# A change to a kernel

A Trainium2 kernel in raw Bass. Each change is traced through the code before it is run; then its result is given, and at the end why.

## The inputs

From the reference program:

~~~python
kernel_name = 'mk_lm_tower_d1_tok_ids768_r4_644d17'
~~~

The reference program's inputs, by name, type and shape:

~~~text
x: int32 [32, 256]
L0_tok_embedding: float32 [8000, 192]
L0_tok_pos_enc: float32 [256, 192]
L0_tok_ln_g: float32 [4, 192]
L0_tok_ln_b: float32 [4, 192]
L0_tok_Win: float32 [4, 384, 192]
L0_tok_b_in: float32 [4, 384]
L0_tok_convw: float32 [4, 192, 4]
L0_tok_convb: float32 [4, 192]
L0_tok_Wd: float32 [4, 192, 192]
L0_tok_bd: float32 [4, 192]
L0_tok_WB: float32 [4, 192, 192]
L0_tok_bB: float32 [4, 192]
L0_tok_WC: float32 [4, 192, 192]
L0_tok_bC: float32 [4, 192]
L0_tok_Wout: float32 [4, 192, 192]
L0_tok_bout: float32 [4, 192]
L0_attn_wq: float32 [192, 192]
L0_attn_bq: float32 [192]
L0_attn_wk: float32 [192, 192]
L0_attn_bk: float32 [192]
L0_attn_wv: float32 [192, 192]
L0_attn_bv: float32 [192]
L0_attn_wo: float32 [192, 192]
L0_attn_bo: float32 [192]
L0_ffn_weight_t: int8 [192, 192]
L0_ffn_bias: float32 [192]
~~~

## The kernel

This version passes the check below. Parts that the changes do not touch are left out, as marked.

~~~python
from contextlib import ExitStack
import numpy as np
import concourse.bass as bass
from concourse import mybir
F32 = mybir.dt.float32
I32 = mybir.dt.int32
U32 = mybir.dt.uint32
BF16 = mybir.dt.bfloat16
ALU = mybir.AluOpType
ACT = mybir.ActivationFunctionType
AX = mybir.AxisListType.X
P = 128
D = 192
HI, LO = 128, 64
S = 256
# ... lines 16 to 18 left out
UV_H, UV_L, UV_V, UV_COLS = 0, 128, 256, 384
# ... lines 20 to 30 left out
def wait(eng, sem, value):
    if isinstance(value, int) and value <= 0:
        return
    eng.wait_ge(sem, value)
def build(nc, tokens, embedding, pos_enc, w_uv_d, w_z_d, w_o_d, gain_d, vec_d, bout, w_qkv_d, b_qkv_d, w_out_d,
          b_out_d, w_ffn_d, b_ffn_d, rope_d, out):
    L = w_uv_d.shape[1]
# ... lines 38 to 42 left out
    with ExitStack() as ctx:
# ... lines 44 to 47 left out
        def sem(name):
            return ctx.enter_context(nc.semaphore(name))
# ... lines 50 to 57 left out
        w_qkv = sb("w_qkv", [P, 3, 3 * D], F32R)
        w_qkv_rest = sb("w_qkv_rest", [P, 2, 3 * D], F32R)
        b_qkv = sb("b_qkv", [P, 3 * D])
        w_out = sb("w_out", [P, 2, D])
        b_out = sb("b_out", [P, D])
        w_ffn_words = sb("w_ffn_words", [P, 2, D // 4], I32)
        w_ffn = sb("w_ffn", [P, 2, D], BF16)
        b_ffn = sb("b_ffn", [P, D])
        rope = sb("rope", [P, 2, 2, 2, R])
        identb = sb("identb", [P, P], BF16)
        identr = sb("identr", [P, P], F32R)
        tok_i = sb("tok_i", [NT, P], I32)
        tok_f = sb("tok_f", [NT, P])
        tok_n = sb("tok_n", [NT, P])
        idx = sb("idx", [P, NT + CT], I32)
        idx4 = sb("idx4", [P, FIRST, CT], I32)
        rows_memory = ctx.enter_context(ExitStack())
        emb = rows_memory.enter_context(nc.sbuf_tensor("emb", [P, FIRST, CT * D], F32))
        raw_qkv = emb[:, 0:3, 0:3 * D]
        layers_memory = ctx.enter_context(ExitStack())
        def sa(name, shape, dt=F32):
            return layers_memory.enter_context(nc.sbuf_tensor(name, shape, dt))
        raw_uv = sa("raw_uv", [P, 3, UV_COLS])
        raw_z = sa("raw_z", [P, 2, Z_COLS])
        gain_rows = sa("gain_rows", [P, 2, P])
        sums = sa("sums", [P, 2, UV_COLS])
        sums_low = sa("sums_low", [LO, 2, UV_COLS])
        w_uv = sa("w_uv", [P, 2, 3, UV_COLS], F32R)
# ... lines 86 to 91 stand in the diff
        ucr_l = sa("ucr_l", [P, 2, 2 * S], F32R)
        ucr_r = sa("ucr_r", [P, 2, 2 * S], F32R)
        w_o = sa("w_o", [P, L, 2, D])
        stats = sa("stats", [P, CT, 6])
        mv = sa("mv", [P, CT, 2])
        lnt = sa("lnt", [P, 3, CT])
        rstd = sa("rstd", [P, 2, CT])
        u_h = sa("u_h", [P, 2, S + 3])
        u_l = sa("u_l", [P, S + 3])
        uc_h = sa("uc_h", [P, 2, 2, S])
        uc_l = sa("uc_l", [P, 2, S])
        sv_h = sa("sv_h", [P, 2, 2 * S])
        sv_l = sa("sv_l", [P, 2, S])
        dc_h = sa("dc_h", [P, 2, 2, S])
        dc_l = sa("dc_l", [P, 2, S])
        inp_h = sa("inp_h", [P, 2, S])
        inp_l = sa("inp_l", [P, S])
        hs_h = sa("hs_h", [P, 2, S])
        hs_l = sa("hs_l", [P, S])
        cb_l = sa("cb_l", [P, 2, S])
        hc_h = sa("hc_h", [P, 2 * S])
        hc_l = sa("hc_l", [P, S])
        ysb = sa("ysb", [P, 2, CT])
        layers_memory.close()
        rows_memory.close()
        xs1 = sb("xs1", [P, 2, 2, 2 * D], F32R)
        h1_t = sb("h1_t", [P, 2, 3, P], F32R)
        st2 = sb("st2", [P, 4, 6])
# ... lines 120 to 141 left out
        (B_UH, B_ZH, B_BH, B_BL, B_VH, B_UVL, B_ZCL, B_CH) = [banks[i // 2][:, i % 2, :] for i in range(8)]
        B_T = (B_BH, B_BL, B_CH)
        B_O = (B_UH, B_ZH)
# ... lines 145 to 151 left out
        s_nbd = sem("s_nbd")
        s_tokstep = sem("s_tokstep")
        s_tokT = sem("s_tokT")
        s_idx = sem("s_idx")
        s_idx4 = sem("s_idx4")
        s_emb = [sem(f"s_emb{k}") for k in range(FIRST)]
        s_pos = sem("s_pos")
        s_wo = sem("s_wo")
        s_layer = [sem(f"s_layer{l}") for l in range(L)]
        gain_spread = sem("gain_spread")
        sums_step = sem("sums_step")
        sums_ready = sem("sums_ready")
        means_done = sem("means_done")
        w_centred = sem("w_centred")
        w_biased = sem("w_biased")
        w_rounded = sem("w_rounded")
        w_split = sem("w_split")
        mean_spread = sem("mean_spread")
        qkv_means = sem("qkv_means")
        qkv_centred = sem("qkv_centred")
        qkv_rounded = sem("qkv_rounded")
        qkv_split = sem("qkv_split")
        x_loaded = sem("x_loaded")
        stats_done = sem("stats_done")
        var_ready = sem("var_ready")
        ln_step = sem("ln_step")
        rstd_ready = sem("rstd_ready")
        xs_rounded = sem("xs_rounded")
# ... lines 180 to 185 stand in the diff
        u_saved = sem("u_saved")
        tap_first_h = sem("tap_first_h")
        tap_first_l = sem("tap_first_l")
        taps = sem("taps")
        uc_rounded = sem("uc_rounded")
        uc_ready = sem("uc_ready")
        sv_l_ready = sem("sv_l_ready")
        sv_ready = sem("sv_ready")
        z_low = sem("z_low")
        bc_low = sem("bc_low")
        zh_done = sem("zh_done")
        z_done = sem("z_done")
        dh_ready = sem("dh_ready")
        decay_ready = sem("decay_ready")
        b_done = sem("b_done")
        c_done = sem("c_done")
        inp_step = sem("inp_step")
        scan_step = sem("scan_step")
        hc_step = sem("hc_step")
        o_done = sem("o_done")
        y_copied = sem("y_copied")
        x_biased = sem("x_biased")
        x_updated = sem("x_updated")
        s_out = [sem(f"s_out{k}") for k in range(2)]
        s_w2 = sem("s_w2")
        s_const = sem("s_const")
        s_identb = sem("s_identb")
        mt_placed = [sem(f"mt_placed{k}") for k in range(2)]
# ... lines 214 to 221 left out
        def half(b):
            return slice(b * LO, (b + 1) * LO)
# ... lines 224 to 251 left out
        def prepared(l, k, place):
            return l + 1 if k == place + (PREP_LATER if l == 0 else 0) and l + 1 < L else None
        SEQ = NT // 2
        LEAD2 = 10
        EARLY = 2
        def steps2(eng, step):
            for m in range(EARLY, LEAD2):
                step(lambda lag, m=m: m if lag is None else seq(m - lag))
            with eng.Fori(0, (SEQ - LEAD2) // 2) as j:
                for s in range(2):
                    step(lambda lag, s=s, j=j: LEAD2 + s + 2 * j if lag is None else (
                        LEAD2 + s - lag + 2 * j, (LEAD2 + s - lag) % 2))
            for m in range(SEQ, SEQ + 7):
                step(lambda lag, m=m: m if lag is None else seq(m - lag))
        def seq(n):
            return (n, n % 2) if 0 <= n < SEQ else None
        def rows_of(n, k):
            return bass.ds((2 * n + k) * D, D)
        B_W, B_S, B_ST, B_OT, B_OT2 = (B_VH, B_UVL), (B_BH, B_BL), (B_UH, B_ZH), B_ZCL, B_CH
        B_SS, B_SST = banks[1][:], banks[0][:]
        B_H1, B_H2, B_MT, B_QK, B_OR, B_V, B_OTT, B_FF, B_WO = (
            B_W[1], B_W[0], B_W[0], (B_W[0], B_W[1]), (B_W[1], B_W[0]), B_W[0], B_W[1], B_W[1], B_W[1])
        B_HEADS = [B_W[k] for k in (0, 1, 0, 1, 0, 0)]
        B_XT = B_OT2[:, S:2 * S]
        block = ctx.enter_context(nc.Block())
        @block.sync
        def _(sp):
            sp.dma_start(tok_i[:], tokens).then_inc(s_tok, 16)
            sp.dma_start(pos[:], pos_enc.rearrange("(h p) d -> p h d", p=P)).then_inc(s_pos, 16)
# ... lines 281 to 287 stand in the diff
            for n in range(2):
                sp.wait_ge(s_emb[n], 16 * CT)
            sp.dma_start(w_o[:], w_o_d).then_inc(s_wo, 16)
            for i in range(L):
                sp.dma_start(bo_row[:, i, :], bout[i:i + 1, :].broadcast_to([P, D])).then_inc(s_wo, 16)
            sp.wait_ge(x_loaded, 6)
            for k, (lo, hi) in enumerate(((0, P), (P, D))):
                sp.dma_start(w_out[0:hi - lo, k, :], w_out_d[lo:hi]).then_inc(s_w2, 16)
                sp.dma_start(w_ffn_words[0:hi - lo, k, :], w_ffn_d[lo:hi]).then_inc(s_w2, 16)
            sp.dma_start(b_qkv[:], b_qkv_d.broadcast_to([P, 3 * D])).then_inc(s_w2, 16)
            sp.dma_start(b_out[:], b_out_d.broadcast_to([P, D])).then_inc(s_w2, 16)
            sp.dma_start(b_ffn[:], b_ffn_d.broadcast_to([P, D])).then_inc(s_w2, 16)
            sp.dma_start(rope[:], rope_d).then_inc(s_w2, 16)
            for l in range(1, L):
                layer_loads(l)
                if l == 1:
                    sp.wait_ge(x_loaded, NCH)
                    sp.dma_start(raw_qkv, w_qkv_d).then_inc(s_w2, 16)
            def step(at):
                it = at(3)
                if it is not None:
                    n, s = it
                    wait(sp, mt_saved, n + 1)
                    for j in range(2):
                        sp.dma_start(q_t[HS * j + AUG:HS * j + AUG + 1, s, :, :].bitcast(F32),
                                     mx_t[j * H // 2:(j + 1) * H // 2, s, :].bitcast(F32)).then_inc(mt_placed[s], 16)
                it = at(7)
                if it is not None:
                    n, s = it
                    wait(sp, y_ready, n + 1)
                    sp.dma_start(out.rearrange("b (k p) d -> b p k d", p=P)[n], y_out[:, s]).then_inc(s_out[s], 16)
            steps2(sp, step)
            for s in range(2):
                sp.wait_ge(s_out[s], 16 * SEQ // 2)
# ... lines 322 to 324 left out
        def _(pool):
# ... lines 326 to 332 left out
                if not isinstance(n, int) or n >= FIRST:
                    wait(pool, x_loaded, n - 1)
                    wait(pool, s_idx4, n)
                nc.gpsimd.tensor_copy(idx4[:, e, :], idx[:, bass.ds(c * CT, CT)]).then_inc(s_idx4, 1)
            def gather(n, c, s):
                e = n if isinstance(n, int) and n < FIRST else s
                for k in range(CT):
                    nc.gpsimd.indirect_dma_start(
                        out=emb[:, e, k * D:(k + 1) * D], out_offset=None, in_=embedding,
                        in_offset=bass.IndirectOffsetOnAxis(ap=idx4[:, e, k:k + 1], axis=0)).then_inc(s_emb[e], 16)
            pool.wait_ge(s_idx, 2)
            for n in range(FIRST):
                index(n, n, n % 2)
            for n in range(FIRST):
                wait(pool, s_idx4, n + 1)
                gather(n, n, n % 2)
                if n == 1:
                    for k, value in enumerate((EPS, -0.5, 1.5)):
                        nc.gpsimd.memset(const[:, k, :], value).then_inc(s_zero, 1)
                    pool.wait_ge(s_zero, 3)
            def place(n, c, s):
                wait(pool, x_loaded, n)
                wait(pool, s_emb[s], 8 * CT * (n - s))
                nc.gpsimd.tensor_tensor(
                    x[:, bass.ds(c * CT * D, CT * D)].rearrange("p (b h d) -> p b (h d)", b=2, h=2),
                    emb[:, s, :].rearrange("p (b h d) -> p b (h d)", b=2, h=2),
                    pos[:].rearrange("p h d -> p (h d)")[:, None, :].broadcast_to([P, 2, 2 * D]),
                    ALU.add).then_inc(x_loaded, 1)
# ... lines 361 to 369 stand in the diff
            def weight_sums(l):
                pool.wait_ge(means_done, l)
                pool.wait_ge(s_layer[l], W_LAYER)
                for j in range(2):
                    nc.gpsimd.tensor_tensor(sums[:, j, :], raw_uv[:, 0, :],
                                            gain[:, l, 0, j:j + 1].broadcast_to([P, UV_COLS]), ALU.mult
                                            ).then_inc(sums_step, 1)
                    nc.gpsimd.tensor_tensor(sums_low[:, j, :], raw_uv[0:LO, 1, :],
                                            gain[0:LO, l, 1, j:j + 1].broadcast_to([LO, UV_COLS]), ALU.mult
                                            ).then_inc(sums_step, 1)
                for j in range(2):
                    pool.wait_ge(sums_step, 4 * (l - 1) + 2 * (j + 1))
                    nc.gpsimd.tensor_tensor(sums[0:LO, j, :], sums[0:LO, j, :], sums_low[:, j, :], ALU.add
                                            ).then_inc(sums_ready, 1)
            LN = 6
            def inverse_deviation(it):
                if it is None:
                    return
                n, l, c, s = it
                ve, y, a = lnt[:, 0, :], lnt[:, 1, :], lnt[:, 2, :]
                wait(pool, var_ready, n + 1)
                wait(pool, xs_ready, n - 1)
                nc.gpsimd.tensor_tensor(ve, mv[:, :, 1], const[:, 0, :], ALU.add).then_inc(ln_step, 1)
                wait(pool, ln_step, LN * n + 1)
                nc.gpsimd.tensor_tensor(y, ve, const[:, 1, :], ALU.pow).then_inc(ln_step, 1)
                wait(pool, ln_step, LN * n + 2)
                nc.gpsimd.tensor_tensor(a, y, y, ALU.mult).then_inc(ln_step, 1)
                wait(pool, ln_step, LN * n + 3)
# ... lines 398 to 415 left out
            def attention_constants():
                pool.wait_ge(uh_done, ITEMS)
# ... lines 418 to 470 left out
            def low_parts(s, t):
                for o, at_ in ((0, DH), (1, 2 * DH)):
                    last = nc.gpsimd.tensor_tensor(
                        parts[:, s, t, o, :, at_:at_ + DH],
                        qk_rows[:, s, t, o * D:(o + 1) * D].rearrange("p (h d) -> p h d", d=DH),
                        parts[:, s, t, o, :, 0:DH].bitcast(F32), ALU.subtract)
# ... lines 477 to 542 left out
                it = at(6)
                if it is not None:
                    n, s = it
                    wait(pool, xn2_ready, n + 1)
                    add_rows(n, b_ffn, x2_biased)
            steps2(pool, step2)
        @block.tensor
        def _(pe):
            pe.wait_ge(s_ident, 2)
            pe.wait_ge(s_tokstep, 4)
            nc.tensor.transpose(B_ZH[:, 0:NT], tok_n[:], ident[0:NT, 0:NT]).then_inc(s_tokT, 1)
            pe.wait_ge(s_ones, 1)
            pe.wait_ge(s_identr, 1)
            def means(l):
                pe.wait_ge(s_layer[l], W_LAYER)
                pe.wait_ge(gain_spread, 2)
                nc.tensor.matmul(B_VH[:, 0:UV_COLS], gain_rows[:, 0, :], raw_uv[:, 0, :], start=True, stop=False)
                nc.tensor.matmul(B_VH[:, 0:UV_COLS], gain_rows[0:LO, 1, :], raw_uv[0:LO, 1, :], start=False, stop=True)
                for g in range(3):
                    c = slice(g * P, (g + 1) * P)
                    o = B_VH[:, UV_COLS + g:UV_COLS + g + 1]
                    nc.tensor.matmul(o, raw_uv[:, 0, c], gain[:, l, 0, 1:2], start=True, stop=False)
                    last = nc.tensor.matmul(o, raw_uv[0:LO, 1, c], gain[0:LO, l, 1, 1:2], start=False, stop=True)
                last.then_inc(means_done, 1)
            def means_of_sums(l):
                pe.wait_ge(mean_spread, 1)
                pe.wait_ge(sums_ready, 2 * l)
                nc.tensor.matmul(B_ZCL[:, 0:UV_COLS], gain_rows[:, 0, :], sums[:, 0, :], start=True, stop=True)
                for g in range(3):
# ... lines 572 to 584 stand in the diff
                          (w_z_rest[:, w_s, 0, c], ucr_h))
                for k, (w, r) in enumerate(passes):
                    done = nc.tensor.matmul(out, w, r[:, s, q], start=first and k == 0,
                                            stop=last and k == len(passes) - 1, skip_group_check=True)
                return done
            def low_pass(l, col, s, b, out, first, last):
                c, w_s = slice(col, col + HI), l % 2
                return nc.tensor.matmul(out, w_z_rest[half(b), w_s, 1, c], ucr_l[half(b), s, b * S:(b + 1) * S],
                                        start=first, stop=last, skip_group_check=True)
            BOTH = slice(0, 2 * S)
            def seq_of(bank, b):
                return bank[:, b * S:(b + 1) * S]
            def uv(it):
                if it is None:
# ... lines 599 to 612 stand in the diff
                n, l, c, s = it
                wait(pe, uc_ready, n + 1)
                wait(pe, x_updated, n - 1)
                wait(pe, decay_ready, n)
                if centred is not None:
                    pe.wait_ge(w_centred, 3 * (centred + 1))
                    pe.wait_ge(w_biased, 2 * centred + 1)
                low_pass(l, Z_H, s, 0, seq_of(B_ZH, 0), True, False).then_inc(z_low, 1)
                low_pass(l, Z_LC, s, 1, seq_of(B_ZCL, 1), True, False).then_inc(z_low, 1)
                full_passes(l, Z_H, s, BOTH, B_ZH[:], False, False)
                wait(pe, z_low, 2 * (n + 1))
                low_pass(l, Z_H, s, 1, seq_of(B_ZH, 1), False, True).then_inc(zh_done, 1)
                low_pass(l, Z_LC, s, 0, seq_of(B_ZCL, 0), False, False)
                full_passes(l, Z_LC, s, BOTH, B_ZCL[:], False, True).then_inc(z_done, 1)
            def transposes(it):
                if it is None:
                    return
                n, l, c, s = it
                wait(pe, xs_ready, n + 1)
                wait(pe, inp_step, 2 * (n - 2))
                for g in range(3):
                    if g == 2:
                        wait(pe, hc_step, 2 * (n - 2) - 1)
                    for k in range(CT):
                        last = nc.tensor.transpose(B_T[g][:, k * P:(k + 1) * P].bitcast(F32R),
                                                   xs[:, k, g * P:(g + 1) * P], identr[:])
                last.then_inc(t_done, 1)
            def rows(it):
# ... lines 641 to 651 left out
                def high(k):
                    return slice(k * P, (k + 1) * P)
                def low(k):
                    return slice((k % 2) * P, (k % 2 + 1) * P)
                for k in range(CT):
                    if k == 2:
                        wait(pe, dh_ready, ahead(n, 2))
                    nc.tensor.matmul(out(k, False), sv_h[:, s, high(k)], w_o[:, l, 0, :], start=(k % 2 == 0), stop=False,
                                     skip_group_check=True)
                wait(pe, hc_step, 2 * (n + 1))
                for k in range(CT):
                    nc.tensor.matmul(out(k, True), hc_h[:, high(k)], ones[:, 0:1], start=False, stop=False,
                                     skip_group_check=True)
                for k in (0, 2, 1, 3):
                    nc.tensor.matmul(out(k, False), sv_l[half(k // 2), s, low(k)], w_o[half(k // 2), l, 1, :],
                                     start=False, stop=True, skip_group_check=True)
                for k in (0, 2, 1, 3):
                    last = nc.tensor.matmul(out(k, True), hc_l[half(k // 2), low(k)], ones[half(k // 2), 0:1],
                                            start=False, stop=True, skip_group_check=True)
                last.then_inc(o_done, 1)
            def b_c(it):
# ... lines 673 to 675 left out
                wait(pe, ht_ready, ahead(n, 3))
# ... lines 677 to 682 left out
                for b in range(2):
                    full_passes(l, B_LOW[b], s, slice(b * S, (b + 1) * S), B_BL[:, 0:S], False, False)
# ... lines 685 to 696 left out
            def rows_turned(src, dst, idn):
                for k in range(2):
                    nc.tensor.transpose(dst[:, k * P:(k + 1) * P], src[:, k, 0:HI], idn)
                for k in range(2):
                    last = nc.tensor.transpose(dst[0:LO, S + k * P:S + (k + 1) * P], src[:, k, HI:D], idn)
                return last
            def both_rows_times(turned, w, cols, dst):
                for k in range(2):
                    nc.tensor.matmul(dst[:, k * D:(k + 1) * D], turned[:, k * P:(k + 1) * P], w[:, 0, cols],
                                     start=(k == 0), stop=False, skip_group_check=True)
                for k in range(2):
                    last = nc.tensor.matmul(dst[:, k * D:(k + 1) * D], turned[0:LO, S + k * P:S + (k + 1) * P],
                                            w[0:LO, 1, cols], start=False, stop=True, skip_group_check=True)
# ... lines 710 to 721 left out
            def scores(it, g):
# ... lines 723 to 727 left out
                for t in range(2):
                    for j in range(2):
                        q = slice(HS * j, HS * j + HS)
# ... lines 731 to 733 left out
            def scores_t(it, g):
# ... lines 735 to 739 left out
                for t in range(2):
                    for j in range(2):
                        q = slice(HS * j, HS * j + HS)
# ... lines 743 to 745 left out
            def values(it, p):
# ... lines 747 to 754 left out
                for t in range(2):
                    for h in range(4):
                        last = nc.tensor.matmul(bank[32 * h:32 * h + 32, c:c + S], v_aug[:, s, t, 4 * p + h, :],
                                                probs[:, (s + p) % 2, h // 2,
                                                      (2 * (h % 2) + t) * S:(2 * (h % 2) + t + 1) * S],
                                                start=(t == 0), stop=(t == 1), skip_group_check=True)
# ... lines 761 to 779 left out
            def qkv_product(t_, cols, dst):
                passes = ((0, w_qkv[:, 0, cols]), (1, w_qkv[:, 1, cols]), (2, w_qkv[:, 2, cols]),
                          (0, w_qkv_rest[:, 0, cols]), (1, w_qkv_rest[:, 1, cols]))
                for k, (g_, w) in enumerate(passes):
                    last = nc.tensor.matmul(dst, h1_t[:, t_, g_, :], w, start=(k == 0), stop=(k == len(passes) - 1))
                return last
            def project_qk(it, t):
# ... lines 787 to 790 left out
                qkv_product(t, slice(0, 2 * D), B_QK[t][:, 0:2 * D]).then_inc(qk_done, 1)
            def project_v(it):
# ... lines 793 to 795 left out
                for t in range(2):
                    last = qkv_product(t, slice(2 * D, 3 * D), B_V[:, t * D:(t + 1) * D])
# ... lines 798 to 813 left out
            def project_o(it):
# ... lines 815 to 818 left out
                both_rows_times(or_t, w_out, slice(0, D), B_WO).then_inc(wo_done, 1)
# ... lines 820 to 825 left out
            def feed_forward(it):
# ... lines 827 to 830 left out
                both_rows_times(xq_t, w_ffn, slice(0, D), B_FF).then_inc(ff_done, 1)
# ... lines 832 to 835 left out
            def step(at, l, k):
                first = l == L and k == 2
# ... lines 838 to 842 left out
                if first:
# ... lines 844 to 848 left out
                if first:
                    project_qk(seq(0), 0)
                b_c(at(3))
                if first:
# ... lines 853 to 927 left out
        def _(act):
            act.wait_ge(s_ident, 2)
            act.activation(identr[:], ident[:], ACT.Identity).then_inc(s_identr, 1)
# ... lines 931 to 933 left out
            def round_weights(l):
# ... lines 935 to 937 left out
                for k in range(2):
                    act.activation(w_z[:, s, k, :], raw_z[:, k, :], ACT.Identity).then_inc(w_rounded, 1)
                act.wait_ge(w_centred, 3 * (l + 1))
                for k in range(3):
                    act.activation(w_uv[:, s, k, :], raw_uv[:, k, :], ACT.Identity).then_inc(w_rounded, 1)
            def v(l, part, which):
                return vec[:, l, part, which:which + 1]
            def save_u(it, part):
# ... lines 946 to 948 left out
                if part:
                    wait(act, ul_done, n + 1)
                    wait(act, taps, 6 * n)
                    for b in range(2):
                        last = act.activation(u_l[half(b), 3:3 + S], B_UVL[0:LO, b * S:(b + 1) * S], ACT.Identity,
                                              bias=v(l, 1, V_BU)[0:LO])
                    last.then_inc(u_saved, 1)
                else:
                    wait(act, uh_done, n + 1)
                    wait(act, taps, 6 * n - 1)
                    act.activation(u_h[:, :, 3:3 + S], B_UH[:].rearrange("p (b t) -> p b t", b=2), ACT.Identity,
                                   bias=v(l, 0, V_BU)).then_inc(u_saved, 1)
            def first_tap(it, part):
# ... lines 962 to 964 left out
                if part:
                    wait(act, uc_ready, n - 1)
                    wait(act, inp_step, 2 * (n - 1))
                    for b in range(2):
                        last = act.activation(uc_l[half(b), s], B_UVL[0:LO, b * S:(b + 1) * S], ACT.Identity,
                                              scale=v(l, 1, V_W3)[0:LO], bias=v(l, 1, V_CB)[0:LO])
                    last.then_inc(tap_first_l, 1)
                else:
                    act.activation(uc_h[:, s], B_UH[:].rearrange("p (b t) -> p b t", b=2), ACT.Identity,
                                   scale=v(l, 0, V_W3), bias=v(l, 0, V_CB)).then_inc(tap_first_h, 1)
            def decay(it):
                if it is None:
                    return
                n, l, c, s = it
                wait(act, zh_done, n + 1)
                wait(act, scan_step, 2 * (n - 1))
                act.activation(dc_h[:, s], B_ZH[:].rearrange("p (b t) -> p b t", b=2), ACT.Sigmoid, scale=-1.0,
                               bias=v(l, 0, V_BD)).then_inc(dh_ready, 1)
                wait(act, z_done, n + 1)
                for b in range(2):
                    act.activation(dc_l[half(b), s], B_ZCL[0:LO, b * S:(b + 1) * S], ACT.Sigmoid, scale=-1.0,
                                   bias=v(l, 1, V_BD)[0:LO])
                wait(act, hc_step, 2 * (n - 1))
                for b in range(2):
                    last = act.activation(cb_l[half(b), s], B_ZCL[LO:P, b * S:(b + 1) * S], ACT.Identity,
                                          bias=v(l, 1, V_BC)[LO:P])
                last.then_inc(decay_ready, 1)
            def save_turned(it):
                if it is None:
                    return
                n, l, c, s = it
                wait(act, t_done, n + 1)
                wait(act, uh_done, n)
# ... lines 998 to 1003 stand in the diff
                n, l, c, s = it
                wait(act, rstd_ready, n + 1)
                wait(act, t_done, n)
                for k in range(CT):
                    last = act.activation(xs[:, k, 0:D], x[:, tile_of(c, k)], ACT.Identity, scale=rstd[:, s, k:k + 1])
                last.then_inc(xs_rounded, 1)
            def round_uc(it):
                if it is None:
                    return
                n, l, c, s = it
                wait(act, taps, 6 * n + 5)
                wait(act, c_done, n - 1)
                for b in range(2):
                    last = act.activation(ucr_l[half(b), s, b * S:(b + 1) * S], uc_l[half(b), s], ACT.Identity)
                last.then_inc(uc_rounded, 1)
                wait(act, taps, 6 * n + 6)
                act.activation(ucr_h[:, s, :], uc_h[:, s].rearrange("p b t -> p (b t)"), ACT.Identity
                               ).then_inc(uc_rounded, 1)
            def gates(it):
                if it is None:
                    return
                n, l, c, s = it
                wait(act, uv_done, n + 1)
                wait(act, o_done, n - 1)
                for b in range(2):
                    last = act.activation(sv_l[half(b), s, :], B_UVL[LO:P, b * S:(b + 1) * S], ACT.Sigmoid,
                                          bias=v(l, 1, V_BV)[LO:P])
                last.then_inc(sv_l_ready, 1)
                act.activation(sv_h[:, s, :], B_VH[:], ACT.Sigmoid, bias=v(l, 0, V_BV)).then_inc(sv_ready, 1)
            round_weights(0)
            def turned(src, dst, t_sem, n, done):
                wait(act, t_sem, n + 1)
                act.activation(dst[:, 0:S], src[:, 0:S], ACT.Identity)
                act.activation(dst[0:LO, S:2 * S], src[0:LO, S:2 * S], ACT.Identity).then_inc(done, 1)
            def save_x1(n, second):
                wait(act, t1_done, 2 * n + (2 if second else 1))
                parts_ = h1_t[:].rearrange("p t g r -> p (t g r)")
                act.activation(parts_[:, 4 * P:6 * P] if second else parts_[:, 0:4 * P],
                               B_H2[:, S:2 * S] if second else B_H1[:], ACT.Identity).then_inc(h1_ready, 1)
# ... lines 1043 to 1050 left out
            def save_heads(it, g):
# ... lines 1052 to 1056 left out
                act.activation(q_t[:, s, g, :], B_HEADS[g][:, 0:S], ACT.Identity)
                act.activation(k_t[:, s, g, :], B_HEADS[g][:, S:2 * S], ACT.Identity).then_inc(tr_saved, 1)
            def high_parts(it, t):
# ... lines 1060 to 1062 left out
                wait(act, roped, 4 * n + 2 * t + 2)
                wait(act, tr_done, 6 * (n - 1))
                for o, at_ in ((0, (0, 2 * DH)), (1, (0, DH))):
                    for a_ in at_:
                        last = act.activation(parts[:, s, t, o, :, a_:a_ + DH],
                                              qk_rows[:, s, t, o * D:(o + 1) * D].rearrange("p (h d) -> p h d", d=DH),
                                              ACT.Identity)
                last.then_inc(hi_ready, 1)
            def save_max(it):
                if it is None:
                    return
                n, s = it
                wait(act, mt_done, n + 1)
                wait(act, mt_placed[s], 16 * (n - s))
                act.activation(mx_t[:, s, :], B_MT[0:H, 0:S], ACT.Identity, scale=-1.0).then_inc(mt_saved, 1)
            def save_o(it):
                if it is None:
                    return
                n, s = it
                wait(act, av_done, 3 * (n + 1))
                act.activation(o_t[:, 0:2 * S], B_OT[:], ACT.Identity)
                act.activation(o_t[:, 2 * S:3 * S], B_OT2[:, 0:S], ACT.Identity).then_inc(ot_saved, 1)
            def step(at, l, k):
                save_u(at(2), 1)
                first_tap(at(2), 1)
                save_u(at(2), 0)
                first_tap(at(2), 0)
                decay(at(3))
                save_turned(at(1))
# ... lines 1092 to 1097 stand in the diff
                    act.wait_ge(qkv_centred, 6)
                    for p in range(3):
                        act.activation(w_qkv[:, p, :], raw_qkv[:, p, :], ACT.Identity).then_inc(qkv_rounded, 1)
                if l == L and k == 0:
                    act.wait_ge(s_w2, W2_ALL)
                    act.activation(w_ffn[:, 0, :], w_ffn_words[:, 0, :].bitcast(I8), ACT.Identity)
                    act.activation(w_ffn[0:LO, 1, :], w_ffn_words[0:LO, 1, :].bitcast(I8), ACT.Identity)
                    act.activation(identb[:], ident[:], ACT.Identity).then_inc(s_identb, 1)
                elif l == L and k == 2:
                    save_x1(0, False)
                    save_x1(0, True)
                    act.wait_ge(s_const, 6)
                    high_parts(seq(0), 0)
                    high_parts(seq(0), 1)
            steps(act, step)
            def step2(at):
                early = isinstance(at(None), int) and at(None) == EARLY
                if early:
                    act.wait_ge(v_done, 1)
                    save_x1(1, False)
                elif isinstance(at(None), int) and at(None) == EARLY + 2:
                    act.wait_ge(x_updated, ITEMS)
                for g in range(6):
                    if g == 1:
                        if at(1) is not None:
                            save_x1(at(1)[0], True)
                        save_max(at(3))
                    if g == 4 and at(5) is not None:
                        turned(B_OTT, or_t, ott_done, at(5)[0], ott_saved)
# ... lines 1127 to 1140 left out
        def _(dve):
# ... lines 1142 to 1152 left out
            dve.wait_ge(s_tokT, 1)
            nc.vector.tensor_copy(idx[:, 0:NT], B_ZH[:, 0:NT]).then_inc(s_idx, 1)
            dve.wait_ge(s_w, 32)
            nc.vector.tensor_scalar(vec[:, :, :, V_BD], vec[:, :, :, V_BD], -1.0, None, ALU.mult).then_inc(s_nbd, 1)
            def v(l, part, which):
                return vec[:, l, part, which:which + 1]
            def spread_gain():
                for k in range(2):
                    nc.vector.tensor_scalar(gain_rows[:, k, :], gain[:, 0, k, 0:1].broadcast_to([P, P]), 1.0 / D, None,
                                            ALU.mult).then_inc(gain_spread, 1)
            def centre_weights(l):
                dve.wait_ge(means_done, l + 1)
                bank = B_VH if l == 0 else B_ZCL
                for k in range(3):
                    nc.vector.scalar_tensor_tensor(out=raw_uv[:, k, :], in0=raw_uv[:, k, :], scalar=gain[:, l, k, 0:1],
                                                   in1=bank[:, 0:UV_COLS], op0=ALU.mult,
                                                   op1=ALU.subtract).then_inc(w_centred, 1)
                whole, low, high = slice(0, P), slice(0, LO), slice(LO, P)
                for part, which, rows, g in ((0, V_BU, whole, 0), (1, V_BU, low, 1), (1, V_BV, high, 1),
                                             (0, V_BV, whole, 2)):
                    b = v(l, part, which)[rows]
                    last = nc.vector.tensor_tensor(b, b, bank[rows, UV_COLS + g:UV_COLS + g + 1], ALU.add)
                last.then_inc(w_biased, 1)
                dve.wait_ge(w_biased, 2 * l + 1)
                for part, rows in ((0, whole), (1, low)):
                    b = v(l, part, V_CB)[rows]
                    last = nc.vector.scalar_tensor_tensor(out=b, in0=v(l, part, V_BU)[rows], scalar=v(l, part, V_W3)[rows],
                                                          in1=b, op0=ALU.mult, op1=ALU.add)
# ... lines 1181 to 1189 stand in the diff
            def centre_qkv(part):
                lo, hi = QKV_COLS[part]
                dve.wait_ge(qkv_means, part + 1)
                for p in range(3):
                    nc.vector.tensor_tensor(raw_qkv[:, p, lo:hi], raw_qkv[:, p, lo:hi], B_ZCL[:, 0:hi - lo],
                                            ALU.subtract).then_inc(qkv_centred, 1)
            def split_qkv():
                dve.wait_ge(qkv_rounded, 3)
                for p in range(2):
                    nc.vector.tensor_tensor(w_qkv_rest[:, p, :], raw_qkv[:, p, :], w_qkv[:, p, :].bitcast(F32),
                                            ALU.subtract).then_inc(qkv_split, 1)
            def place(n):
                wait(dve, x_loaded, n)
                dve.wait_ge(s_emb[n], 16 * CT)
                nc.vector.tensor_tensor(
                    x[:, n * CT * D:(n + 1) * CT * D].rearrange("p (b h d) -> p b (h d)", b=2, h=2),
                    emb[:, n, :].rearrange("p (b h d) -> p b (h d)", b=2, h=2),
                    pos[:].rearrange("p h d -> p (h d)")[:, None, :].broadcast_to([P, 2, 2 * D]),
                    ALU.add).then_inc(x_loaded, 1)
            def rows_there(it):
                if it is None:
                    return
                n, l, c, s = it
                wait(dve, x_loaded, n + 1 if l == 0 else 0)
                wait(dve, x_updated, n - NCH + 1 if l > 0 else 0)
                wait(dve, var_ready, n)
            def statistics(it):
                if it is None:
# ... lines 1218 to 1235 left out
            def rest_of_rows(it):
# ... lines 1237 to 1240 left out
                for k in range(CT):
                    last = nc.vector.scalar_tensor_tensor(out=xs[:, k, D:2 * D], in0=x[:, tile_of(c, k)],
                                                          scalar=rstd[:, s, k:k + 1], in1=xs[:, k, 0:D].bitcast(F32),
                                                          op0=ALU.mult, op1=ALU.subtract)
# ... lines 1245 to 1259 left out
            def rest_of_uc(it, part):
# ... lines 1261 to 1264 left out
                if part == 0:
                    nc.vector.tensor_tensor(ucr_r[:, s, :], uc_h[:, s].rearrange("p b t -> p (b t)"),
                                            ucr_h[:, s, :].bitcast(F32), ALU.subtract).then_inc(uc_ready, 1)
                else:
                    for b in range(2):
                        q = slice(b * S, (b + 1) * S)
                        nc.vector.tensor_tensor(ucr_l[half(1 - b), s, q], uc_l[half(b), s],
                                                ucr_l[half(b), s, q].bitcast(F32), ALU.subtract)
# ... lines 1273 to 1336 left out
            def norm_statistics(first, second):
                for it, k0 in ((first, 0), (second, 2)):
# ... lines 1339 to 1342 left out
            def norm_variances(first, second):
                for it, k0 in ((first, 0), (second, 2)):
# ... lines 1345 to 1348 left out
            def norm_rows(m, it, k0, dst, done):
# ... lines 1350 to 1353 left out
                for k in range(2):
                    last = nc.vector.tensor_scalar(dst[:, k, :], x[:, rows_of(n, k)], mv2[:, k0 + k, 0:1],
                                                   rstd2[:, k0 + k:k0 + k + 1], ALU.subtract, ALU.mult)
                last.then_inc(done, 1)
            def rest_of_rows2(m, it):
# ... lines 1359 to 1362 left out
                for k in range(2):
                    last = nc.vector.scalar_tensor_tensor(out=xs1[:, s, k, D:2 * D], in0=x[:, rows_of(n, k)],
                                                          scalar=rstd2[:, k:k + 1], in1=xs1[:, s, k, 0:D].bitcast(F32),
                                                          op0=ALU.mult, op1=ALU.subtract)
# ... lines 1367 to 1410 left out
            def quantise(it, k):
# ... lines 1412 to 1421 left out
                else:
                    wait(dve, q_step, 2 * n + 2)
                    wait(dve, xt_done, n)
                    nc.vector.tensor_scalar(xq[:], xn2[:], ROUND, None, ALU.subtract).then_inc(xq_ready, 1)
# ... lines 1426 to 1483 left out
            def step2(at):
                m, first, second = at(None), at(0), at(6)
# ... lines 1486 to 1488 left out
                norm = first is not None or second is not None
# ... lines 1490 to 1495 left out
                if norm:
                    norm_statistics(first, second)
# ... lines 1498 to 1504 left out
                if norm:
                    norm_variances(first, second)
# ... lines 1507 to 1519 left out
                rest_of_rows2(m, first)
# ... lines 1521 to 1540 left out
def kernel(**inputs):
# ... lines 1542 to 1547 left out
    def columns(m, order):
        mats = [m[k][:, :HI] if high else m[k][:, HI:] for k, high in order]
# ... lines 1550 to 1553 left out
    uv = _np.stack([uv[:HI], _np.concatenate([uv[HI:], uv[:LO]], axis=0), uv[LO:]], axis=2)
    mats["0"] = _np.zeros_like(mats["B"])
    z = columns(mats, (("z", 1), ("z", 0), ("C", 0), ("0", 0), ("B", 0), ("0", 0), ("B", 1), ("C", 1)))
    z = _np.stack([z[:HI], _np.concatenate([z[HI:], z[HI:]], axis=0)], axis=2)
    wo = g["L0_tok_Wout"].transpose(2, 0, 1)
    wo = _np.stack([wo[:HI], _np.concatenate([wo[HI:], wo[HI:]], axis=0)], axis=2)
    ln = _np.stack([g["L0_tok_ln_g"], g["L0_tok_ln_b"]], axis=-1).transpose(1, 0, 2)
    ln = _np.stack([ln[:HI], _np.concatenate([ln[HI:], ln[:LO]], axis=0), ln[LO:]], axis=2)
    qkv = _np.concatenate([g["L0_attn_wq"], g["L0_attn_wk"], g["L0_attn_wv"]], axis=0).T
    qkv = _np.stack([qkv[:HI], _np.concatenate([qkv[HI:], qkv[:LO]], axis=0), qkv[LO:]], axis=1)
# ... lines 1564 to 1567 left out
    vec = _np.stack([vec[:HI], _np.concatenate([vec[HI:], vec[HI:]], axis=0)], axis=2)
# ... lines 1569 to 1584 left out
~~~

## The check

Each version is built for the chip and then run in the instruction-level simulator with its race detector on. The run must end, and the outputs must be finite and agree with the reference within bounds. A version can fail by a data race, a semaphore race, a deadlock, NaN or inf, wrong values, a read of memory that it has not written, or a refusal by the build. The simulator fills memory that was never written with NaN and refuses most reads of bytes that still belong to an earlier tile.

## Change 1, to the kernel above

~~~diff
--- before.py
+++ after.py
@@ -86,6 +86,7 @@
         w_uv_rest = sa("w_uv_rest", [P, 2, 2, UV_COLS], F32R)
         xs = sa("xs", [P, CT, 2 * D], F32R)
         ht = [sa(f"ht_{k}", [P, 2 * S], F32R) for k in range(3)]
+        ht_low = sa("ht_low", [P, 2 * S], F32R)
         w_z = sa("w_z", [P, 2, 2, Z_COLS], F32R)
         w_z_rest = sa("w_z_rest", [P, 2, 2, Z_COLS], F32R)
         ucr_h = sa("ucr_h", [P, 2, 2 * S], F32R)
@@ -180,6 +181,7 @@
         xs_ready = sem("xs_ready")
         t_done = sem("t_done")
         ht_ready = sem("ht_ready")
+        ht_low_ready = sem("ht_low_ready")
         uh_done = sem("uh_done")
         ul_done = sem("ul_done")
         uv_done = sem("uv_done")
@@ -281,7 +283,7 @@
             sp.dma_start(gain[:], gain_d).then_inc(s_w, 16)
             sp.dma_start(vec[:], vec_d).then_inc(s_w, 16)
             def layer_loads(l):
-                wait(sp, w_split, 4 * l)
+                wait(sp, w_split, 5 * l)
                 sp.dma_start(raw_uv[:], w_uv_d[:, l]).then_inc(s_layer[l], 16)
                 sp.dma_start(raw_z[:], w_z_d[:, l]).then_inc(s_layer[l], 16)
             layer_loads(0)
@@ -361,9 +363,12 @@
             def split_weights(l):
                 s = l % 2
                 pool.wait_ge(w_rounded, 5 * (l + 1))
-                for k in range(2):
-                    nc.gpsimd.tensor_tensor(w_uv_rest[:, s, k, :], raw_uv[:, k, :], w_uv[:, s, k, :].bitcast(F32),
-                                            ALU.subtract).then_inc(w_split, 1)
+                for k, rows_, at_ in ((0, slice(0, P), 0), (1, half(0), 1), (2, half(1), 1)):
+                    if k > 0:
+                        pool.wait_ge(w_split, 5 * l + k)
+                    nc.gpsimd.tensor_tensor(w_uv_rest[rows_, s, at_, :], raw_uv[rows_, k, :],
+                                            w_uv[rows_, s, k, :].bitcast(F32), ALU.subtract).then_inc(w_split, 1)
+                pool.wait_ge(w_split, 5 * l + 3)
                 for k in range(2):
                     nc.gpsimd.tensor_tensor(w_z_rest[:, s, k, :], raw_z[:, k, :], w_z[:, s, k, :].bitcast(F32),
                                             ALU.subtract).then_inc(w_split, 1)
@@ -572,13 +577,18 @@
                     last = nc.tensor.matmul(B_ZCL[:, UV_COLS + g:UV_COLS + g + 1], sums[:, 1, g * P:(g + 1) * P],
                                             ones[:, 0:1], start=True, stop=True)
                 last.then_inc(means_done, 1)
-            def uv_product(l, col, out):
+            def uv_passes(l, col, out, first):
                 c, s = slice(col, col + HI), l % 2
                 passes = ((w_uv[:, s, 0, c], ht[0]), (w_uv[:, s, 1, c], ht[1]), (w_uv[:, s, 2, c], ht[2]),
-                          (w_uv_rest[:, s, 0, c], ht[0]), (w_uv_rest[:, s, 1, c], ht[1]))
+                          (w_uv_rest[:, s, 0, c], ht[0]))
                 for k, (w, r) in enumerate(passes):
-                    last = nc.tensor.matmul(out[:], w, r[:], start=(k == 0), stop=(k == len(passes) - 1))
+                    last = nc.tensor.matmul(out[:], w, r[:], start=first and k == 0, stop=not first and k == 3,
+                                            skip_group_check=True)
                 return last
+            def uv_low(l, col, b, out, first):
+                return nc.tensor.matmul(out[:], w_uv_rest[half(b), l % 2, 1, col:col + HI],
+                                        (ht_low if b else ht[1])[half(b), :], start=first, stop=not first,
+                                        skip_group_check=True)
             def full_passes(l, col, s, q, out, first, last):
                 c, w_s = slice(col, col + HI), l % 2
                 passes = ((w_z[:, w_s, 0, c], ucr_h), (w_z[:, w_s, 1, c], ucr_l), (w_z[:, w_s, 0, c], ucr_r),
@@ -599,14 +609,18 @@
                     return
                 n, l, c, s = it
                 if first_of_layer(it):
-                    pe.wait_ge(w_split, 4 * (l + 1))
+                    pe.wait_ge(w_split, 5 * (l + 1))
                 wait(pe, ht_ready, n + 1)
                 wait(pe, sv_l_ready, n)
-                uv_product(l, UV_L, B_UVL).then_inc(ul_done, 1)
+                uv_passes(l, UV_L, B_UVL, True)
                 wait(pe, sv_ready, n)
-                uv_product(l, UV_V, B_VH).then_inc(uv_done, 1)
+                wait(pe, ht_low_ready, n + 1)
+                uv_low(l, UV_L, 0, B_UVL, False).then_inc(ul_done, 1)
+                uv_low(l, UV_V, 1, B_VH, True)
+                uv_passes(l, UV_V, B_VH, False).then_inc(uv_done, 1)
                 wait(pe, x_updated, n - 2)
-                uv_product(l, UV_H, B_UH).then_inc(uh_done, 1)
+                uv_passes(l, UV_H, B_UH, True)
+                uv_low(l, UV_H, 0, B_UH, False).then_inc(uh_done, 1)
             def z_c(it, centred):
                 if it is None:
                     return
@@ -998,6 +1012,13 @@
                 for g in range(3):
                     last = act.activation(ht[g][:], B_T[g][:], ACT.Identity)
                 last.then_inc(ht_ready, 1)
+            def low_again(it):
+                if it is None:
+                    return
+                n, l, c, s = it
+                wait(act, ht_ready, n + 1)
+                wait(act, uv_done, n)
+                act.activation(ht_low[half(1), :], ht[1][half(0), :].bitcast(F32), ACT.Identity).then_inc(ht_low_ready, 1)
             def round_rows(it):
                 if it is None:
                     return
@@ -1092,6 +1113,7 @@
                 round_rows(at(0))
                 round_uc(at(2))
                 gates(at(2))
+                low_again(at(1))
                 if (to := prepared(l, k, PREP_ROUND)) is not None:
                     round_weights(to)
                 if l == L - 1 and k == QKV_ROUND:
@@ -1181,9 +1203,9 @@
                 last.then_inc(w_biased, 1)
             def split_weights():
                 dve.wait_ge(w_rounded, 5)
-                for k in range(2):
-                    nc.vector.tensor_tensor(w_uv_rest[:, 0, k, :], raw_uv[:, k, :], w_uv[:, 0, k, :].bitcast(F32),
-                                            ALU.subtract).then_inc(w_split, 1)
+                for k, rows_, at_ in ((0, slice(0, P), 0), (1, half(0), 1), (2, half(1), 1)):
+                    nc.vector.tensor_tensor(w_uv_rest[rows_, 0, at_, :], raw_uv[rows_, k, :],
+                                            w_uv[rows_, 0, k, :].bitcast(F32), ALU.subtract).then_inc(w_split, 1)
                 for k in range(2):
                     nc.vector.tensor_tensor(w_z_rest[:, 0, k, :], raw_z[:, k, :], w_z[:, 0, k, :].bitcast(F32),
                                             ALU.subtract).then_inc(w_split, 1)
~~~

### Trace

1. The hunks in order.
 - `ht_low`: `[P, 2*S]` F32R in the layers' memory, 512 × 4 = 2048 bytes per partition, between `ht` and `w_z`.
 - `ht_low_ready`: a new semaphore.
 - `layer_loads`: wait on `w_split` goes from 4l to 5l.
 - Pool `split_weights`: three `w_uv_rest` subtractions instead of two, with waits at 5l+1, 5l+2, 5l+3.
 - PE `uv_product` becomes `uv_passes` (four K=128 passes) and `uv_low` (one K=64 pass).
 - PE `uv`: wait 5(l+1), new order over B_UVL, B_VH, B_UH, and a wait on `ht_low_ready`.
 - ACT `low_again`: defined, and called after `gates(at(2))`.
 - DVE `split_weights`: the same three subtractions for layer 0.

2. Do the operands hold the right rows? The host stacks `uv[:HI]`, `concat(uv[HI:], uv[:LO])`, `uv[LO:]`. Plane 1 holds weight rows 128..191 on partitions 0..63 and rows 0..63 on 64..127. Plane 2 holds 64..191, so its partitions 64..127 hold rows 128..191. `xs` columns 0..191 are the rounded x and 192..383 its rest. `ht[1]` therefore holds rounded rows 128..191 on partitions 0..63 and rest rows 0..63 above.
 - New `w_uv_rest[.., 1, :]`: `half(0)` from plane 1 gives the rest of rows 128..191. `half(1)` from plane 2 gives the rest of the same rows.
 - `ht_low[half(1)]` is copied from `ht[1][half(0)]`, the rounded rows 128..191, so both forms of `uv_low` compute the same product. Only rest times rest over rows 0..63 is dropped, a second-order term. Values hold.

3. Are all bytes written before use? `ht_low` is written on partitions 64..127 only, and `(ht_low if b else ht[1])[half(b), :]` reads only those. `w_uv_rest` plane 1 is written on both halves, for layer 0 by DVE and for later layers by Pool. All three raw planes have been centred and rounded: `w_rounded` gets 2 + 3 = 5 per layer, and the waits ask for 5(l+1). Closed.

4. `w_split` by hand. Layer 0: DVE gives 3 + 2 = 5. Layer 1 on Pool: after k=0 the count is 6, the wait at k=1 asks 5+1 = 6; k=2 asks 7; the next asks 8; the two z parts bring 10. A wait for 6 needs all five DVE increments plus Pool's first, so no other set can meet it. Layer l ends at 5(l+1), which PE asks. `layer_loads(1)` asks 5, the end of layer 0's reads of `raw_uv` and `raw_z`. Could an unprinted line still use 4? The printed uses are all changed; the rest cannot be checked.

5. PSUM groups. UV_L: `uv_passes(.., True)` starts at k=0 with no stop, then `uv_low(.., False)` accumulates and stops. UV_V: `uv_low(.., True)` starts with M=128 and N=512, so the whole bank's bits are set; the four passes then add and the last stops. UV_H is like UV_L. Each output is 128 × 512 fp32, one full bank, and no other group is open in that bank. The Trainium skill's PSUM page says a first_mm clears the bank's bits and a later matmul adds where bits are set, which fits.

6. Do two row tiles meet in one bank? The PSUM page warns that writes from different row tiles of one tiling mode into one bank × quadrant collide. Here `uv_low(UV_L, 0)` is row half 0 into B_UVL, and its neighbour `uv_low(UV_V, 1)` is row half 1 into B_VH: different banks. B_UH gets only half 0. The following z low passes go to B_ZH and B_ZCL. `rows` uses B_UH with half 0 only (half 1 goes to B_ZH), and its earlier use is separated by `wait(pe, x_updated, n - 2)` before UV_H. Closed for the printed lines.

7. Bank reuse. B_UVL is guarded by `sv_l_ready, n` before its first write. B_VH is guarded by `sv_ready, n` before `uv_low(UV_V, 1)`. Readers of B_UVL wait on `ul_done`, now on the last L matmul; `gates` waits on `uv_done`. Both increments sit on the last writer, and matmuls complete in program order.

8. `ht_low` ordering. Read after write: PE waits `ht_low_ready, n + 1` before reading. Write after read: `wait(act, uv_done, n)`, whose increment for item n-1 sits on a matmul after the read of `ht_low`. The copy reads `ht[1]` behind `wait(act, ht_ready, n + 1)`, an explicit completion on its own engine. The next `save_turned` overwrites `ht[1]` after `uh_done, n`, and PE reaches that only after `ht_low_ready`. For n = 0 these waits ask 0 and 1. For the last item they ask ITEMS-1 and ITEMS.

9. Can PE and ACT lock? In step m, ACT runs `decay(m-3)`, `save_turned(m-1)`, `round_rows(m)`, `round_uc(m-2)`, `gates(m-2)`, `low_again(m-1)`. PE's `uv(m-1)` now needs `low_again(m-1)`. It already needed `sv_ready` ≥ m-1, which is `gates(m-2)`, issued directly before. Everything ahead of `low_again` was thus already ahead of `uv(m-1)`. Its own wait, `uv_done` ≥ m-1, is the one `gates(m-2)` has passed. At m = 1 `gates` is absent; the new dependency is on `round_rows(1)`, which needs `t_done` ≥ 1 (before `uv(0)`) and `rstd_ready` ≥ 2. That chain is x loading, statistics and `inverse_deviation` with `xs_ready` ≥ 0, none of which prints a need for `uv(0)`. No cycle shows.

10. Operand legality. ACT reads SBUF partitions 0..63 and writes 64..127; the output is F32R and the input is bitcast to F32. The matmul's two operands both start at partition 64. Each subtraction has both inputs at the same start partition, so the quadrant hang on DVE does not arise. Pool touches SBUF only.

11. Space and overlay. Growth is 2 KiB, and the total cannot be formed because several allocations are left out. The layers' buffers after `ht` move up 2048 bytes under the attention buffers that later reuse that memory. Could an early attention write now hit a live buffer? `attention_constants` waits `uh_done, ITEMS`, which also ends all use of `ht_low`. `w_z` and its successors move away from that start, but a write that formerly met `stats` or `u_h` could now meet `w_o`, which is read late. The offsets that decide this are left out, so this remains a residual risk.

12. Weighing. No printed fault remains. The riskiest new access is PE's read of `ht_low[half(1)]` against ACT's next copy, closed by `wait(pe, ht_low_ready, n + 1)` and `wait(act, uv_done, n)`. The shifted overlay is an open point, and would likely show as a race. The forecast is a pass.

Verdict before the run: it passes the check (chance of passing: 76 in 100).

### Result

The version passed the check. It also gave the right result on a Trainium2 chip.

## Why change 1 passed

A near version failed with a data race:

~~~text
RaceCondition: Serialization hazard (Pool instruction with Q7 core 0 reading SBUF partitions 64-79 then Pool instruction with Q7 core 4 reading SBUF partitions 64-79): the earlier instruction is Pool instruction #247 and engine Pool is only synchronized with Pool instructions through #246 when the current instruction issues; two Q7 cores both reading, or both writing, the same 16 SBUF partitions at the same time can corrupt data and hang the Pool engine (seen on trn2 hardware). Make the Pool engine wait for the earlier instruction's completion before it issues the current one.
Earlier instruction:
[cut]
~~~

From that version to this one:

~~~diff
--- before.py
+++ after.py
@@ -369,4 +369,5 @@
                     nc.gpsimd.tensor_tensor(w_uv_rest[rows_, s, at_, :], raw_uv[rows_, k, :],
                                             w_uv[rows_, s, k, :].bitcast(F32), ALU.subtract).then_inc(w_split, 1)
+                pool.wait_ge(w_split, 5 * l + 3)
                 for k in range(2):
                     nc.gpsimd.tensor_tensor(w_z_rest[:, s, k, :], raw_z[:, k, :], w_z[:, s, k, :].bitcast(F32),
~~~

The easiest place to break is the Pool engine's `split_weights`. The code now issues subtractions that start at different partitions. For k=0 the start is 0, so core 4 serves partitions 64-79. For k=2 the rows are `half(1)`, start 64, so core 0 serves 64-79. The next instruction, the first `w_z_rest` subtraction, starts at 0 again and gives 64-79 back to core 4.

The rule comes from the message: two Q7 cores must not both read, or both write, the same 16 partitions at once, so Pool must wait for the earlier instruction's completion. The GPSIMD page supplies the background: consecutive Pool instructions are no barrier between cores.

The near version lacked `pool.wait_ge(w_split, 5 * l + 3)`. Its message names core 0 on 64-79, then core 4 on 64-79, with Pool synchronized only through #246. Likely #247 is the k=2 subtraction and #246 the k=1 one, since the last wait then reached 5l+2.

Here the three increments bring `w_split` to 5l+3, and the wait holds the `w_z_rest` subtractions until k=2 is complete. Before k=2, `pool.wait_ge(w_split, 5 * l + k)` at 5l+2 covers the opposite change from k=0. The k=1 instruction starts at 0, so its cores match those of k=0.

The trace in hindsight. The outcome was reached without the risk that the near version exposes. No step's words on the Pool waits are false. Step 4 counted the Pool waits correctly (6, 7, 8, then 10 for layer 1) but only as semaphore arithmetic. Step 10 dismissed the engine with "Pool touches SBUF only" and did not work out which cores serve `half(1)`. Step 12 then ranked the `ht_low` read as riskiest; its ordering lines do hold.

The pass settles, for this build, the space total and the shifted overlay of step 11, the unseen uses of `w_split` in step 4 and the absence of a deadlock in step 9. Steps 4, 9 and 11 rested partly on left-out lines. The separate chip run gave the right result.

To carry over. When a change adds Pool instructions on a partition slice that starts off 0, map each one's Q7 cores from its start partition and check for a completion wait before and after it wherever another core takes the same 16 partitions.
